# A change to a kernel

A Trainium2 kernel in raw Bass. Each change is traced through the code before it is run; then its result is given, and at the end why.

## The inputs

The reference program's inputs, by name, type and shape:

~~~text
x: float32 [3125, 256]
src: int32 [50000]
dst: int32 [50000]
edge_weight: float32 [50000]
L0_gnn_fc_w: float32 [3, 256, 256]
L0_gnn_fc_b: float32 [3, 256]
L0_gnn_ch_w: float32 [3, 4, 64, 64]
L0_gnn_ch_b: float32 [3, 4, 64]
L0_gnn_mlp_w: float32 [256, 768]
L0_gnn_mlp_b: float32 [256]
L1_gnn_theta_w: float32 [256, 256]
L1_gnn_theta_b: float32 [256]
L1_gnn_phi_w: float32 [256, 256]
L1_gnn_phi_b: float32 [256]
L2_gnn_W: float32 [256, 256]
L2_gnn_a_left: float32 [8, 32]
L2_gnn_a_right: float32 [8, 32]
L3_gnn_thetas: float32 [3, 256, 256]
L3_gnn_phis: float32 [3, 256, 256]
L3_gnn_gammas: float32 [3, 256]
L3_gnn_betas: float32 [3, 256]
~~~

## The kernel

This version passes the check below. Parts that the changes do not touch are left out, as marked.

~~~python
import concourse.bass as bass
from concourse import mybir
from contextlib import ExitStack, contextmanager
F32 = mybir.dt.float32
BF16 = mybir.dt.bfloat16
F16 = mybir.dt.float16
I32 = mybir.dt.int32
ALU = mybir.AluOpType
ACT = mybir.ActivationFunctionType
AX = mybir.AxisListType
ds = bass.ds
P = 128
N = 3125
E = 50000
D = 256
NT = (N + P - 1) // P
NP = NT * P
LAST = N - (NT - 1) * P
GT = 4
NG = -(-E // (P * GT))
SETS = 6
DEEP = 2 * SETS
ET = NG * GT
EP = ET * P
CHAIN = ET
# ... lines 26 to 28 left out
HEADS = 8
TW = D + HEADS
RW = D + 2 * HEADS
# ... lines 32 to 36 left out
LAYERS = 3
# ... lines 38 to 42 left out
        self.eng, self.sem, self.n, self.turn, self.per, self.at = eng, sem, 0, 0, 0, 0
# ... lines 44 to 61 left out
        self.turn, self.per, self.n = 0, 0, start + turns * per
# ... lines 63 to 78 left out
class Gathered:
    def __init__(self, sem):
        self.sem, self.before = sem, 0
    def arrived(self, eng, dmas):
        eng.wait_ge(self.sem, dmas * 16 + self.before)
    def close(self, dmas):
        self.before += 16 * dmas
class Stage:
# ... lines 87 to 89 left out
    def sem(self, name):
        self.sems.append(self.stack.enter_context(self.nc.semaphore(f"{self.name}_{name}")))
        return self.sems[-1]
# ... lines 93 to 96 left out
        before, Stage.used = Stage.used, sorted(s.num for s in self.sems)
# ... lines 98 to 109 left out
def build(nc, a, out):
    top = ExitStack()
    Stage.used = []
    with top:
# ... lines 114 to 118 left out
        def carve(base, *wanted):
            at, made = 0, []
            for shape, dt in wanted:
                n = 1
                for k in shape:
                    n *= k
                words = n if dt in (F32, I32) else -(-n // 2)
                v = base[:, at:at + words]
                if dt != F32:
                    v = v.bitcast(dt)
                names = "abcd"[:len(shape)]
                if len(shape) > 1:
                    v = v.rearrange(f"p ({' '.join(names)}) -> p {' '.join(names)}", **dict(zip(names, shape)))
                made.append(v)
                at += words
            assert at <= base.shape[1], (at, base.shape)
            return made
        X = sb("X", [P, NT, D])
        ARENA = sb("ARENA", [P, NT * 3 * RW])
        AGW_BASE = ARENA[:, 0:NT * RW]
        AGW = AGW_BASE.rearrange("p (t d) -> p t d", d=RW)
        AGG = AGW[:, :, 0:D]
        C = ARENA[:, NT * RW:NT * 2 * RW].rearrange("p (t d) -> p t d", d=RW)
        YBASE = ARENA[:, NT * 2 * RW:NT * 3 * RW]
# ... lines 143 to 153 left out
        HB = 14
# ... lines 155 to 163 left out
        NST, LOWE = sb("NST", [P, ET]), sb("LOWE", [P, ET])
# ... lines 165 to 170 left out
        before = sb("before", [P, P])
# ... lines 172 to 174 left out
        GW = sb("GW", [P, LAYERS, 2, D])
        GB = sb("GB", [P, LAYERS, D])
        TURNED = sb("TURNED", [P, (3 * LAYERS + 3) * 2 * D])
        MW, TH1, DF1, W2, TH3, DF3 = carve(TURNED, ((LAYERS, 2, D), F32), *[((2, D), F32)] * 3, *[((LAYERS, 2, D), F32)] * 2)
# ... lines 179 to 183 left out
        SRCI, BYSRC = sb("SRCI", [P, ET], I32), sb("BYSRC", [P, ET], I32)
# ... lines 185 to 214 left out
        def setup():
            whole, part = E // CHAIN, E % CHAIN
# ... lines 217 to 227 left out
            steps = ET // HB
            half = steps // 2
            u = NODE_UNROLL
            with Stage(nc, "set") as st:
# ... lines 232 to 234 left out
                (zeroed, filled, prev_in, padded, blank, src_in, dst_in, w_in, gcn_in, x_in, rest_in, cast_dst,
                 hot_sem, made, held, summed, wide, gw_made, gw_moved, chain,
                 spread_sem, picked, rooted, masks, xturned, xt, product, scaled, done, stored, row_stored) = (st.sem(n) for n in names)
# ... lines 238 to 242 left out
                def _(eng):
# ... lines 244 to 261 left out
                    eng.memset(misc[0:1, 0:RW], 0.0).then_inc(zeroed, 1)
                    eng.memset(low_sent, LOW).then_inc(zeroed, 1)
                    eng.wait_ge(zeroed, 8)
                    eng.memset(sent[0:1, D + HEADS:RW], LOW).then_inc(zeroed, 1)
# ... lines 266 to 271 left out
                def _(eng):
                    def edges(columns, flat, sem):
                        eng.dma_start(columns[0:whole, :], flat[0:whole * CHAIN].rearrange("(p t) -> p t", t=CHAIN)).then_inc(sem, 16)
                        eng.dma_start(columns[whole:whole + 1, 0:part], flat[whole * CHAIN:E].rearrange("(o t) -> o t", o=1)).then_inc(sem, 16)
# ... lines 276 to 309 left out
                    for k in range(NT // u):
                        eng.wait_ge(done, (k + 1) * u)
                        eng.dma_start(T[k * u * P:(k + 1) * u * P, :].rearrange("(t p) d -> p t d", p=P),
                                      AGG[:, k * u:(k + 1) * u, :]).then_inc(stored, 16)
# ... lines 314 to 318 left out
                def _(eng):
# ... lines 320 to 359 left out
                    def multiply(t, slot, _):
                        eng.wait_ge(xt, t + 1)
                        if t < 4:
                            eng.wait_ge(held, steps + 2)
                            eng.wait_ge(gw_moved, 2 * LAYERS)
                        else:
                            eng.wait_ge(scaled, t - 3)
                        for k in range(2):
                            last = eng.matmul(wide_ps[:, t % 4, 0:D], XT[:, slot, k * P:(k + 1) * P], GW[:, 0, k, :],
                                              start=k == 0, stop=k == 1)
                        last.then_inc(product, 1)
                    pipelined(NT, u, eng, (turn, 2), (multiply, 0), flat=True)
                @block.vector
                def _(eng):
                    c = Count(eng, chain)
                    eng.memset(SRCI[pads, part:ET], N).then_inc(padded, 1)
                    eng.memset(dst_i[pads, part:ET], N).then_inc(padded, 1)
                    eng.memset(WE[pads, part:ET], 0.0).then_inc(padded, 1)
# ... lines 378 to 406 left out
                    eng.wait_ge(summed, steps + 1)
# ... lines 408 to 437 left out
                def _(eng):
                    eng.wait_ge(dst_in, 32)
                    eng.wait_ge(padded, 4)
                    eng.activation(DSTF[:, :], dst_i, ACT.Copy).then_inc(cast_dst, 1)
                    eng.sem_inc(held, 2)
                    def hold(first, turns):
                        with eng.Fori(0, turns) as i:
                            for b in range(2):
                                n = i * 2 + (first + b)
                                eng.wait_ge(made, n + 3)
                                eng.activation(HIST[0:HI, ds(n * HB, HB), :],
                                               wide_ps[0:HI, b, 0:HB * LO].rearrange("p (k l) -> p k l", l=LO), ACT.Copy).then_inc(held, 1)
                    hold(0, half // 2)
                    for l in range(LAYERS):
                        eng.wait_ge(gw_made, 2 * l + 1)
                        eng.activation(GW[:, l], wide_ps[:, 2, :].rearrange("p (k d) -> p k d", k=2), ACT.Copy).then_inc(gw_moved, 1)
                        eng.wait_ge(gw_made, 2 * l + 2)
                        eng.activation(GB[:, l, :], wide_ps[:, 3, 0:D], ACT.Copy).then_inc(gw_moved, 1)
# ... lines 456 to 458 left out
                    def take(t, slot, _):
# ... lines 460 to 462 left out
                        eng.activation(XT[:, slot, :], cols[:, t % 3, 0:D], ACT.Copy).then_inc(xt, 1)
                    def scale(t, slot, _):
# ... lines 465 to 469 left out
                        eng.activation(TMP[:, slot, :], wide_ps[:, t % 4, 0:D], ACT.Copy, scale=norm_out[:, t:t + 1]).then_inc(scaled, 1)
# ... lines 471 to 504 left out
        def mark(eng, first, flag, marked):
            for t in range(NT):
                eng.indirect_dma_start(flag, bass.IndirectOffsetOnAxis(ap=first[:, t:t + 1], axis=0),
                                       ones[:, 0:1], None, bounds_check=EP - 1, oob_is_err=False).then_inc(marked.sem, 16)
        def numbers_and_weights_beside(st, name):
            names = ("dhot", "dmade", "raw_in", "ph3_in", "ready", "wmade", "wmoved", "chain", "summed", "above", "spread",
                     "picked", "rooted", "over", "reached")
            (dhot, dmade, raw_in, ph3_in, ready, wmade, wmoved, chain, summed, above, spread_sem,
             picked, rooted, over, reached) = (st.sem(f"side_{n}") for n in names)
# ... lines 514 to 525 left out
            steps = NT // u
# ... lines 527 to 556 left out
            def on_vector(eng):
# ... lines 558 to 573 left out
                def chains(n, w, i):
# ... lines 575 to 585 left out
                    if i == steps:
                        eng.wait_ge(over, done + steps)
# ... lines 588 to 598 left out
                    if i == steps + 2:
                        eng.wait_ge(over, done + steps + 1)
# ... lines 601 to 653 left out
            def on_tensor(eng):
                def extras(g, q, turn):
# ... lines 656 to 670 left out
                    if chain_step(g) is not None:
# ... lines 672 to 680 left out
                        if i == steps + 1:
                            eng.wait_ge(reached, done + steps + 1)
# ... lines 683 to 696 left out
            def on_scalar(eng):
                def extras(g, q, turn):
                    j = turn_of(g - 1)
                    if j is not None:
                        eng.wait_ge(wmade, j + 1)
                        eng.activation(turns[j][1], wp[:, :].rearrange("p (k d) -> p k d", k=2), ACT.Copy).then_inc(wmoved, 1)
# ... lines 703 to 707 left out
        RANKS = ET // RB // 2
        def rank_beside(layer):
            first = (layer - 1) * RANKS
            steps = RANKS
            def beside(st, name):
                names = ("hot", "flipped", "taken", "met", "passed", "ranked")
                hot, flipped, taken, met, passed, ranked = (st.sem(n) for n in names)
# ... lines 715 to 718 left out
                def at(phase, fn):
# ... lines 720 to 723 left out
                def on_vector(eng):
                    eng.sem_inc(ranked, 2)
                    def one_hots(k, b):
# ... lines 727 to 729 left out
                    def places(k, b):
# ... lines 731 to 739 left out
                        eng.tensor_tensor(pos[:, ds((k + first) * RB, RB)], rank[:, 1, :], rank[:, 0, :], ALU.subtract).then_inc(ranked, 1)
# ... lines 741 to 761 left out
                def on_scalar(eng):
                    eng.sem_inc(taken, 1)
                    def take(k, b):
# ... lines 765 to 768 left out
                        eng.activation(rank_tf[0:HI, b, :], turned_hot[0:HI, 0, :], ACT.Copy).then_inc(taken, 1)
# ... lines 770 to 772 left out
        def order_beside(st, name):
            payload, placed, opened, summed, digits_chain = (st.sem(n) for n in ("payload", "placed", "opened", "summed", "digits"))
# ... lines 775 to 781 left out
            def on_vector(eng):
# ... lines 783 to 788 left out
                def one_hots(g, q, turn):
# ... lines 790 to 839 left out
        def node_products(name, stage, w1, out1, w2=None, out2=None, gather=None, table=None, table2=None, scatter=None, marks=None,
# ... lines 841 to 843 left out
            with Stage(nc, name) as st:
                names = ("staged", "turned", "xt", "made", "moved", "done", "chain", "passed", "stored", "selected", "crossed", "mended",
                         "ends_turned", "carried")
                staged, turned, xt, made, moved, done, chain, passed, stored, selected, crossed, mended, ends_turned, carried = (st.sem(n) for n in names)
                got = gathered[0:NT // u]
                if norm is not None:
                    added, aggregated, rooted, factors, apart = (
                        st.sem(n) for n in ("added", "aggregated", "rooted", "factors", "apart"))
# ... lines 852 to 857 left out
                if gather is not None or scatter is not None or marks is not None:
                    @block.gpsimd
                    def _(eng):
                        if gather is not None:
                            rows, index = gather
                            for t in range(NT):
                                got[t % u].arrived(eng, t // u)
                                eng.indirect_dma_start(AGG[:, t, :], None, rows,
                                                       bass.IndirectOffsetOnAxis(ap=index[:, t:t + 1], axis=0)).then_inc(got[t % u].sem, 16)
                        if marks is not None:
                            mark(eng, *marks, scatter_sem)
                        if scatter is not None:
                            source, rows, index = scatter
                            for t in range(NT):
                                eng.wait_ge(done, u + t + 1)
                                eng.indirect_dma_start(rows, bass.IndirectOffsetOnAxis(ap=index[:, t:t + 1], axis=0),
                                                       source[:, t, :], None, bounds_check=EP - 1, oob_is_err=False).then_inc(scatter_sem.sem, 16)
# ... lines 875 to 877 left out
                def _(eng):
# ... lines 879 to 917 left out
                    def ahead(t, slot, turn):
                        if gather is not None:
                            got[slot].arrived(eng, turn + 1)
                            eng.wait_ge(crossed, t + (u + 1))
                            eng.tensor_tensor(tile_of(AGG, t), xps[:, t % 2, 0:D], tile_of(AGG, t), ALU.add).then_inc(mended, 1)
# ... lines 923 to 974 left out
                def _(eng):
                    eng.sem_inc(xt, u)
                    if crossing:
                        eng.wait_ge(ends_turned, 2)
                        eng.activation(CARRY, mps[:, 1, 0:D], ACT.Copy).then_inc(carried, 1)
                    def ahead(t, slot, _):
                        eng.wait_ge(turned, t + (u + 1))
                        eng.wait_ge(made_free, t + 1)
                        eng.activation(C[:, t, 0:D] if keep_turned else XT[:, slot, :], tps[:, t % 2, 0:D], ACT.Copy).then_inc(xt, 1)
# ... lines 984 to 992 left out
                    def keep(t, slot, _):
                        eng.wait_ge(factors, t * 2 + 2)
                        eng.activation(tile_of(X, t), tile_of(X, t), ACT.Identity,
                                       bias=shift[:, slot:slot + 1], scale=factor[:, slot:slot + 1]).then_inc(staged, 1)
# ... lines 997 to 1017 left out
        def stage_gcn(layer):
            def stage(eng, t, slot, chain, staged):
                eng.scalar_tensor_tensor(TMP2[:, slot, :], tile_of(AGG, t), norm_in[:, ds(t, 1)], CHB[:, layer, :],
# ... lines 1021 to 1024 left out
        def gcn_table(layer):
            def out1(eng, t, slot, ps):
                return eng.activation(TMP[:, slot, :], ps, ACT.Copy, scale=norm_out[:, ds(t, 1)])
            def out2(eng, t, slot, ps, done):
                eng.tensor_tensor(tile_of(X, t), ps[:, D:2 * D], tile_of(X, t), ALU.add)
                eng.scalar_tensor_tensor(tile_of(AGG, t), GB[:, layer, :], norm_out[:, ds(t, 1)], TMP[:, slot, :],
                                         ALU.mult, ALU.add).then_inc(done, 1)
            return out1, out2
        def nothing_beside(st, name):
            return {}
        def edge_pass(name, index, ops, mask, weighted, beside=nothing_beside, picks=()):
            op0, op1 = ops
            sets = SETS if weighted or picks else DEEP
            U = 2 * sets
            more, = carve(AGW_BASE, ((SETS * GT, D), F32))
            def slot(g, k):
                at = g % sets * GT + k
# ... lines 1042 to 1048 stand in the diff
                got = gathered[0:sets]
                stored = [st.sem(f"stored{b}") for b in range(OB // 2)]
                moved, linked = (st.sem(n) for n in ("moved", "linked"))
                if weighted:
# ... lines 1053 to 1058 stand in the diff
                flat = side.get("flat", True)
                def beside_on(engine, eng):
                    return side[engine](eng) if engine in side else ([], [])
                block = st.block()
                @block.sync
                def _(eng):
                    def store(g, q, turn):
                        if g % 2:
                            eng.wait_ge(linked, g * GT + (GT + 8))
                            pair = O[:, g % OB - 1:g % OB + 1, :, :].rearrange("p g k d -> p (g k) d")
                            eng.dma_start(PRC[:, (g - 1) * GT:(g + 1) * GT, :], pair).then_inc(stored[g % OB // 2], 16)
                    early, late = beside_on("sync", eng)
                    pipelined(NG, U, eng, *early, (store, 0), *late, flat=flat)
                    for b in range(OB // 2):
                        eng.wait_ge(stored[b], 16 * -(-(NG // 2 - b) // (OB // 2)))
                @block.gpsimd
                def _(eng):
                    for g in range(NG):
                        q = g % sets
                        if g >= sets and weighted:
# ... lines 1079 to 1081 left out
                        for k in range(GT - (g in pick_of)):
                            t = g * GT + k
                            eng.indirect_dma_start(slot(g, k), None, T,
                                                   bass.IndirectOffsetOnAxis(ap=index[:, t:t + 1], axis=0)).then_inc(got[q].sem, 16)
                @block.tensor
                def _(eng):
                    def spread_nodes(i):
                        if i < len(picks):
                            eng.wait_ge(laid, i + 1)
                            if i >= 2:
                                eng.wait_ge(hots, (i - 1) * BITS)
                            eng.matmul(rows_ps[:, i % 2, 0:P], ones[:, :], diag[:, i % 2, :], start=True, stop=True).then_inc(spread, 1)
                    def pick(g, q, turn):
                        if g not in pick_of:
                            return
                        i = pick_of[g]
# ... lines 1098 to 1110 stand in the diff
                    if steps:
                        pipelined(NG, U, eng, *steps, flat=flat)
                    if "tensor_end" in side:
                        side["tensor_end"](eng)
                @block.scalar
                def _(eng):
                    def move(g, q, turn):
                        got[g % sets].arrived(eng, dmas(g))
                        for h in range(2):
                            eng.wait_ge(linked, g * GT + (2 * h + 2))
                            bank = mv[:, 2 * (q % 2) + h, :]
                            for k in range(2):
# ... lines 1123 to 1130 stand in the diff
                def _(eng):
                    eng.sem_inc(linked, 8)
                    def link(g, q, turn):
                        for k in range(GT):
                            if k == 0 and g >= OB and g % 2 == 0:
                                eng.wait_ge(stored[g % OB // 2], g // OB * 16)
                            if not weighted:
                                if k == 0:
                                    got[g % sets].arrived(eng, dmas(g))
                                here = slot(g, k)
                                if k == GT - 1 and g in pick_of:
                                    eng.wait_ge(used, (pick_of[g] + 1) * BITS)
                                    here = made_ps[:, pick_of[g] % 4, 0:D]
# ... lines 1144 to 1153 left out
                    def lay_out(g, q, turn):
                        if g in pick_of:
# ... lines 1156 to 1158 left out
                            eng.tensor_scalar(diag[:, i % 2, :], ident[:, :], node_of[:, g:g + 1], None, ALU.mult).then_inc(laid, 1)
                    def one_hots(g, q, turn):
                        if g in pick_of:
                            i = pick_of[g]
                            eng.wait_ge(spread, i + 1)
                            for c in range(BITS):
                                if i >= 2:
                                    eng.wait_ge(used, (i - 2) * BITS + c + 1)
                                at = slice(c * CH, (c + 1) * CH)
                                eng.tensor_tensor(hot_rows[:, i % 2, at, :], rows_ps[:, i % 2, 0:P].unsqueeze(1).broadcast_to([P, CH, P]),
                                                  key[:, at].unsqueeze(2).broadcast_to([P, CH, P]), ALU.is_equal).then_inc(hots, 1)
                    if picks:
# ... lines 1171 to 1177 stand in the diff
                        side["vector_end"](eng)
            for q in range(sets):
                got[q].close(dmas(NG - 1 - (NG - 1 - q) % sets))
        CT = C[:, :, 0:D].rearrange("p t (k n) -> p t k n", k=2)
        BNS, BMV, BF = sb("BNS", [P, 2, 7, 6]), sb("BMV", [P, 2, 2]), sb("BF", [P, 2, 2])
        def batch_norm(name, layer, gather, w1=None, table=None, out_rows=None):
            u = NODE_UNROLL
            SELS, CARRY, HALVES = carve(GBASE, ((u, P), F32), ((D,), F32), ((2, P), F32))
            with Stage(nc, name) as st:
                names = ("chain", "selected", "crossed", "mended", "ends_turned", "carried", "turned", "evicted", "rooted", "normed",
                         "made", "moved", "stored", "spread", "rooted_rows", "scaled_rows", "done")
                (chain, selected, crossed, mended, ends_turned, carried, turned, evicted, rooted, normed,
                 made, moved, stored, spread, rooted_rows, scaled_rows, done) = (st.sem(n) for n in names)
# ... lines 1191 to 1195 left out
                def _(eng):
                    rows, index = gather
                    for t in range(NT):
                        got[t % u].arrived(eng, t // u)
                        eng.indirect_dma_start(AGG[:, t, :], None, rows,
                                               bass.IndirectOffsetOnAxis(ap=index[:, t:t + 1], axis=0)).then_inc(got[t % u].sem, 16)
                @block.tensor
                def _(eng):
# ... lines 1204 to 1212 left out
                    def turn(t):
# ... lines 1214 to 1217 left out
                        for k in range(2):
                            at = slice(k * P, (k + 1) * P)
                            eng.matmul(tps[:, t % 2, at], AGG[0:n, t, at], ident[0:n, :], start=True, stop=False)
                            last = eng.matmul(tps[:, t % 2, at], C[0:n, t, at], ident[0:n, :], start=False, stop=True)
# ... lines 1222 to 1239 left out
                def _(eng):
                    eng.wait_ge(ends_turned, 2)
                    eng.activation(CARRY, ps[:, 1, 0:D], ACT.Copy).then_inc(carried, 1)
# ... lines 1243 to 1248 left out
                    for c in range(NT // u):
                        for k in range(2):
                            tiles = CT[:, c * u:(c + 1) * u, k, :]
                            eng.activation(tiles, tiles, ACT.Relu, bias=BF[:, k, 1:2], scale=BF[:, k, 0:1]).then_inc(normed, 1)
                    if w1 is None:
                        for c in range(NT // u):
                            at = slice(c * u, (c + 1) * u)
                            eng.wait_ge(spread, c + 1)
                            eng.activation(RST[:, at], RST[:, at], ACT.Sqrt).then_inc(rooted_rows, 1)
                            eng.wait_ge(scaled_rows, c + 1)
                            for t in range(c * u, (c + 1) * u):
                                eng.activation(X[:, t, :], X[:, t, :], ACT.Identity, bias=NMR[:, t:t + 1], scale=RST[:, t:t + 1]).then_inc(done, 1)
                @block.vector
                def _(eng):
# ... lines 1263 to 1295 left out
                    c.link(eng.tensor_tensor(BF[:, :, 1], BETT[:, 2 * layer:2 * layer + 2], BF[:, :, 1], ALU.subtract))
                    eng.sem_inc(rooted, 1)
                    if w1 is not None:
                        for t in range(NT):
                            eng.wait_ge(made, t + 1)
                            eng.tensor_copy(AGG[:, t, :], ps[:, t % 4, 0:D]).then_inc(moved, 1)
                        return
                    def rows_of(k):
# ... lines 1304 to 1313 left out
                        at = slice(k * u, (k + 1) * u)
                        c.link(eng.tensor_scalar(RST[:, at], MV[:, at, 1], EPS, None, ALU.add))
                        eng.sem_inc(spread, 1)
                    def factors_of(k):
                        at = slice(k * u, (k + 1) * u)
                        eng.wait_ge(rooted_rows, k + 1)
                        c.link(eng.reciprocal(RST[:, at], RST[:, at]))
                        c.link(eng.scalar_tensor_tensor(NMR[:, at], MV[:, at, 0], -1.0, RST[:, at], ALU.mult, ALU.mult))
# ... lines 1322 to 1328 left out
                def _(eng):
                    for k in range(NT // u):
                        if w1 is not None:
                            eng.wait_ge(moved, (k + 1) * u)
                            eng.dma_start(table[k * u * P:(k + 1) * u * P, :].rearrange("(t p) d -> p t d", p=P),
                                          AGG[:, k * u:(k + 1) * u, :]).then_inc(stored, 16)
# ... lines 1335 to 1341 left out
            for g in got:
                g.close(u)
        def all_beside(*parts):
            def beside(st, name):
                sides = [part(st, name) for part in parts]
                def steps_on(engine):
                    def steps(eng):
                        lists = [side[engine](eng) for side in sides if engine in side]
                        return [x for early, _ in lists for x in early], [x for _, late in lists for x in late]
                    return steps
                ends = {k: side[k] for side in sides for k in side if k.endswith("_end")}
                return dict({engine: steps_on(engine) for engine in ("vector", "tensor", "scalar", "sync")}, **ends)
            return beside
        def own_term_beside(w, bias=None):
            def beside(st, name):
                made, moved = st.sem("own_made"), st.sem("own_moved")
                own = st.stack.enter_context(nc.psum_tensor(f"{name}_own", [P, 2, 512], F32))
                def on_tensor(eng):
                    def multiply(g, q, turn):
                        if g < NT:
                            if g >= 2:
                                eng.wait_ge(moved, g - 1)
                            for k in range(2):
                                last = eng.matmul(own[:, g % 2, 0:D], CT[:, g, k, :], w[:, k, :], start=k == 0, stop=k == 1 and bias is None)
                            if bias is not None:
                                last = eng.matmul(own[:, g % 2, 0:D], ones[0:1, :], bias[0:1, :], start=False, stop=True)
                            last.then_inc(made, 1)
                    return [], [(multiply, 0)]
                def on_scalar(eng):
                    def move(g, q, turn):
                        if g < NT:
                            eng.wait_ge(made, g + 1)
                            eng.activation(C[:, g, 0:D], own[:, g % 2, 0:D], ACT.Copy).then_inc(moved, 1)
                    return [], [(move, 0)]
                return dict(tensor=on_tensor, scalar=on_scalar)
            return beside
        def copy_to(dst):
            def out1(eng, t, slot, ps):
                return eng.activation(tile_of(dst, t), ps, ACT.Copy)
            return out1
        def flow_l0():
            for l in range(LAYERS):
                edge_pass(f"e{l}", SRCI, (ALU.mult, ALU.add), NST, True, rank_beside(l) if l else numbers_and_weights_beside)
                if l < LAYERS - 1:
                    out1, out2 = gcn_table(l + 1)
                    node_products(f"n{l + 1}", stage_gcn(l), GW[:, l + 1], out1, MW[:, l], out2,
                                  gather=(PR, end_sum), table=(AGG, T), crossing=0)
                else:
                    def out1(eng, t, slot, ps):
                        return eng.activation(TMP[:, slot, :], ps, ACT.Copy)
# ... lines 1392 to 1394 left out
        def flow_l1():
            def add_bias(eng, t):
                return eng.tensor_tensor(tile_of(X, t), tile_of(X, t), MB[:, :], ALU.add)
            node_products("n4", None, DF1, copy_to(AGG), table=(AGG, T), norm=(add_bias,), marks=(first_src, flag_src),
                          keep_turned=True)
            edge_pass("e3", SRCI, (ALU.add, ALU.max), LOWE, False, all_beside(order_beside, own_term_beside(TH1, B1)))
        def attention_pass():
            W1, W2_ = BT + 1, BT + 2
            raw = YBASE[:, 0:ET * HEADS]
            HW = HEADS * W2_
            ER, WL, WM, EM, run, zed, lrelu, score, prob, DEN, low_by, same_by, scaled_row, first_i, er_first = carve(
                AGW_BASE, ((ET + 2, HEADS), F32), ((NB, W2_), F32), ((NB, W2_), F32), ((2, 2, HW), F32), ((HW,), F32),
# ... lines 1407 to 1411 left out
            with Stage(nc, "att") as st:
                got = gathered[0:SETS]
                stored = [st.sem(f"stored{b}") for b in range(OB)]
                names = ("raw_in", "first", "er_in", "flags_in", "masks", "packed", "chain", "scored", "expd", "dens", "rowed", "weighed", "linked",
                         "dens_in", "rescaled", "made")
                (raw_in, first, er_in, flags_in, masks, packed, chain, scored, expd, dens, rowed, weighed, linked,
                 dens_in, rescaled, made) = (st.sem(n) for n in names)
# ... lines 1419 to 1422 left out
                def _(eng):
                    eng.dma_start(raw, ERE.rearrange("(p c) h -> p (c h)", p=P)).then_inc(raw_in, 16)
                    eng.wait_ge(masks, 1)
                    eng.dma_start(LOWE[:, :], flag_src.rearrange("(p c) o -> p (c o)", p=P)).then_inc(flags_in, 16)
# ... lines 1427 to 1432 left out
                    for k in range(OB):
                        eng.wait_ge(stored[k], 16 * -(-(NG - k) // OB))
                @block.gpsimd
                def _(eng):
                    eng.wait_ge(first, 1)
                    eng.indirect_dma_start(er_first, None, ERT, bass.IndirectOffsetOnAxis(ap=first_i, axis=0)).then_inc(er_in, 16)
                    for g in range(NG):
# ... lines 1440 to 1442 left out
                        for k in range(GT):
                            t = g * GT + k
                            eng.indirect_dma_start(G[:, q * GT + k, :], None, T2,
                                                   bass.IndirectOffsetOnAxis(ap=SRCI[:, t:t + 1], axis=0)).then_inc(got[q].sem, 16)
                @block.scalar
                def _(eng):
                    def pack(b, q, turn):
# ... lines 1450 to 1454 left out
                        for window, by in ((WL, low_by[:, q % 2, 0:HW]), (WM, same_by[:, q % 2, :])):
                            eng.activation(heads(by), window[:, ds(b, 1), :].broadcast_to([P, HEADS, W2_]), ACT.Copy)
# ... lines 1457 to 1460 left out
                        eng.activation(heads(EM[:, q % 2, 0])[:, :, 1:W1], rows.rearrange("p t h -> p h t"), ACT.Copy).then_inc(packed, 1)
# ... lines 1462 to 1469 left out
                    def rows_of_block(b, q, turn):
# ... lines 1471 to 1475 left out
                        eng.activation(OA[:, q % 2, :, TW:RW], heads(EM[:, q % 2, 1])[:, :, 1:W1].rearrange("p h t -> p t h"), ACT.Copy).then_inc(rowed, 1)
                    pipelined(NB, U, eng, (pack, 1), (exps, 1), (rows_of_block, 0), flat=True)
                @block.vector
                def _(eng):
# ... lines 1480 to 1500 left out
                    def soft(b, q, turn):
# ... lines 1502 to 1522 left out
                        eng.tensor_tensor(score[:, i], lrelu[:, 0], lrelu[:, 1], ALU.subtract).then_inc(scored, 1)
# ... lines 1524 to 1575 left out
        def attention_nodes(w1, table):
            u = NODE_UNROLL
            ONE = 4 * u
            with Stage(nc, "comb") as st:
# ... lines 1580 to 1582 left out
                (chain, expd, scored, turned, back, maxed, weights, weighted, selected, crossed, filled,
                 weighed, pooled, spread, rooted_rows, scaled_rows, staged, xturned, xt, made, moved, moved_last,
                 stored) = (st.sem(n) for n in names)
# ... lines 1586 to 1605 left out
                def _(eng):
                    for t in range(NT):
                        got = gathered[t // u]
                        eng.indirect_dma_start(YW[:, t, :], None, PA, bass.IndirectOffsetOnAxis(ap=end_sum[:, t:t + 1], axis=0)).then_inc(got.sem, 16)
# ... lines 1610 to 1615 left out
                def _(eng):
                    eng.transpose(t8[H8, 0:P], ENDS_A[:, TW:RW], ident[:, :]).then_inc(turned, 1)
                    eng.wait_ge(maxed, 2)
                    eng.transpose(tk, S8[H8, 1, :], ident[H8, H8]).then_inc(back, 1)
                    eng.wait_ge(weighted, 3)
                    for t in range(NT):
# ... lines 1622 to 1625 left out
                        eng.matmul(across[:, t % 3, TW:RW], SELS[:, t % RING, 1, :], ends[:, TW:RW], start=True, stop=True).then_inc(crossed, 1)
# ... lines 1627 to 1644 left out
                def _(eng):
                    eng.wait_ge(weights, 1)
                    eng.activation(zc[:, 3], zc[:, 2], ACT.Exp).then_inc(weights, 1)
                    for t in range(NT):
                        eng.wait_ge(crossed, t + 1)
                        eng.activation(AGW[:, t, 0:TW], across[:, t % 3, 0:TW], ACT.Copy).then_inc(filled, 1)
                        eng.activation(AGW[:, t, TW:RW], across[:, t % 3, TW:RW], ACT.Identity, bias=ALONE[:, 0, t:t + 1]).then_inc(filled, 1)
# ... lines 1652 to 1657 left out
                    def evict(t):
                        eng.wait_ge(made, t + 1)
                        eng.activation(AGG[:, t, :], mps[:, t % 2, 0:D], ACT.Copy).then_inc(moved, 1)
                    square_roots(0)
                    square_roots(1)
                    for k in range(NT // u):
                        eng.wait_ge(scaled_rows, k + 1)
                        for t in range(k * u, (k + 1) * u):
                            eng.activation(X[:, t, :], X[:, t, :], ACT.Identity, bias=NMR[:, t:t + 1], scale=RST[:, t:t + 1]).then_inc(staged, 1)
                        for t in range(k * u, (k + 1) * u):
                            eng.wait_ge(xturned, t + 1)
                            eng.activation(C[:, t, 0:D], tps[:, t % 2, 0:D], ACT.Copy).then_inc(xt, 1)
# ... lines 1670 to 1674 left out
                def _(eng):
# ... lines 1676 to 1687 left out
                    eng.tensor_tensor(ends[:, 0:D].rearrange("p (h d) -> p h d", h=HEADS), ENDS_A[:, 0:D].rearrange("p (h d) -> p h d", h=HEADS),
                                      zc[:, 3].unsqueeze(2).broadcast_to([P, HEADS, D // HEADS]), ALU.mult).then_inc(weighted, 1)
                    eng.tensor_tensor(ends[:, D:TW], ENDS_A[:, D:TW], zc[:, 3], ALU.mult).then_inc(weighted, 1)
                    eng.tensor_copy(ends[:, TW:RW], tk).then_inc(weighted, 1)
# ... lines 1692 to 1696 left out
                    def scores(k):
# ... lines 1698 to 1707 left out
                        c.link(eng.tensor_tensor(z_[:, :, T], l_[:, :, T], top_[:, T].unsqueeze(1).broadcast_to([P, 3, u, HEADS]), ALU.subtract))
# ... lines 1709 to 1760 left out
                    for t in range(ONE, NT):
                        eng.wait_ge(made, t + 1)
                        eng.tensor_copy(AGG[:, t, :], mps[:, t % 2, 0:D]).then_inc(moved_last, 1)
                @block.sync
                def _(eng):
                    for k in range(NT // u):
# ... lines 1767 to 1770 left out
                        eng.dma_start(table[k * u * P:(k + 1) * u * P, :].rearrange("(t p) d -> p t d", p=P),
                                      AGG[:, k * u:(k + 1) * u, :]).then_inc(stored, 16)
                    eng.wait_ge(stored, NT // u * 16)
            for k in range(NT // u):
                gathered[k].close(u)
        def flow_l2():
            def out2(eng, t, slot, ps, done):
                eng.tensor_copy(tile_of(C[:, :, D:RW], t), ps[:, D:D + 2 * HEADS]).then_inc(done, 1)
            def own_term(eng, t):
                return eng.tensor_tensor(tile_of(AGG, t), tile_of(C[:, :, 0:D], t), tile_of(AGG, t), ALU.add)
            def positive(eng, t):
                return eng.scalar_tensor_tensor(tile_of(X, t), tile_of(AGG, t), 0.0, tile_of(X, t), ALU.max, ALU.add)
            node_products("n5", None, W2, copy_to(C[:, :, 0:D]), WA, out2, table=(C[:, :, 0:TW], T2), table2=(C[:, :, TW:RW], ERT),
# ... lines 1784 to 1790 stand in the diff
                if l < LAYERS - 1:
                    batch_norm(f"bn{l}", l, (PR, end_src), w1=TH3[:, l + 1], table=T)
                else:
                    batch_norm(f"bn{l}", l, (PR, end_src), out_rows=out)
        setup()
        flow_l0()
        flow_l1()
        flow_l2()
        flow_l3()
INPUTS = ["x", "src", "dst", "edge_weight",
          "L0_gnn_fc_w", "L0_gnn_fc_b", "L0_gnn_ch_w", "L0_gnn_ch_b", "L0_gnn_mlp_w", "L0_gnn_mlp_b",
          "L1_gnn_theta_w", "L1_gnn_theta_b", "L1_gnn_phi_w", "L1_gnn_phi_b",
          "L2_gnn_W", "L2_gnn_a_left", "L2_gnn_a_right",
# ... lines 1804 to 1818 left out
~~~

## The check

Each version is built for the chip and then run in the instruction-level simulator with its race detector on. The run must end, and the outputs must be finite and agree with the reference within bounds. A version can fail by a data race, a semaphore race, a deadlock, NaN or inf, wrong values, a read of memory that it has not written, or a refusal by the build. The simulator fills memory that was never written with NaN and refuses most reads of bytes that still belong to an earlier tile.

## Change 1, to the kernel above

~~~diff
--- before.py
+++ after.py
@@ -1042,7 +1042,12 @@
                 return G[:, at, 0:D] if at < SETS * GT else more[:, at - SETS * GT, :]
             pick_of = {g: i for i, g in enumerate(picks)}
             CH, BITS = 5, NT // 5
-            hot_rows, diag, node_of, key = carve(YBASE, ((2, NT, P), F32), ((2, P), F32), ((NG,), F32), ((NT,), F32))
+            high, hot_rows, diag, node_of, key = carve(YBASE, ((NT, D), BF16), ((2, NT, P), BF16), ((2, P), F32), ((NG,), F32), ((NT,), F32))
+            SPLIT, RES = 3, GW[:, :, :, :].rearrange("p l k d -> p (l k) d")
+            def split_tiles(g):
+                return range(g * SPLIT, min((g + 1) * SPLIT, NT))
+            def lower(j):
+                return AGW_BASE[:, j * RW:j * RW + D].bitcast(BF16).rearrange("p (k d) -> p k d", k=2)
             def dmas(g):
                 return sum(GT - (k in pick_of) for k in range(g % sets, g + 1, sets))
             with Stage(nc, name) as st:
@@ -1053,6 +1058,7 @@
                     mv = st.stack.enter_context(nc.psum_tensor(f"{name}_mv", [P, 4, 2 * D], F32))
                 if picks:
                     keyed, laid, spread, hots, used = (st.sem(n) for n in ("keyed", "laid", "spread", "hots", "used"))
+                    highs, rests, mids, lows = (st.sem(n) for n in ("highs", "rests", "mids", "lows"))
                     rows_ps = st.stack.enter_context(nc.psum_tensor(f"{name}_pr", [P, 2, 512], F32))
                     made_ps = st.stack.enter_context(nc.psum_tensor(f"{name}_pm", [P, 4, 512], F32))
                 side = beside(st, name)
@@ -1098,13 +1104,17 @@
                         if i == 0:
                             spread_nodes(0)
                         spread_nodes(i + 1)
+                        if i == 0:
+                            eng.wait_ge(lows, NT)
                         if i >= 4:
                             eng.wait_ge(linked, (picks[i - 4] + 1) * GT + 8)
                         for c in range(BITS):
                             eng.wait_ge(hots, i * BITS + c + 1)
                             for j in range(c * CH, (c + 1) * CH):
                                 n = P if j < NT - 1 else LAST
-                                last = eng.matmul(made_ps[:, i % 4, 0:D], hot_rows[0:n, i % 2, j, :], AGG[0:n, j, :], start=j == 0, stop=j == NT - 1)
+                                for k, part in enumerate((high[0:n, j, :], lower(j)[0:n, 0, :], lower(j)[0:n, 1, :])):
+                                    last = eng.matmul(made_ps[:, i % 4, 0:D], hot_rows[0:n, i % 2, j, :], part,
+                                                      start=j == 0 and k == 0, stop=j == NT - 1 and k == 2)
                             last.then_inc(used, 1)
                     early, late = beside_on("tensor", eng)
                     steps = [*early, *([(pick, 0)] if picks else []), *late]
@@ -1123,8 +1133,16 @@
                                 last = eng.activation(bank[:, k * D:(k + 1) * D], slot(g, 2 * h + k), ACT.Copy,
                                                       scale=WE[:, ds(g * GT + (2 * h + k), 1)])
                             last.then_inc(moved, 1)
+                    def take_high(g, q, turn):
+                        for j in split_tiles(g):
+                            eng.activation(high[:, j, :], AGG[:, j, :], ACT.Copy).then_inc(highs, 1)
+                    def take_middle(g, q, turn):
+                        for j in split_tiles(g):
+                            eng.wait_ge(rests, j + 1)
+                            eng.activation(lower(j)[:, 0, :], RES[:, j % (2 * SPLIT), :], ACT.Copy).then_inc(mids, 1)
                     early, late = beside_on("scalar", eng)
-                    steps = [*early, *([(move, 0)] if weighted else []), *late]
+                    splitting = [(take_high, 2), (take_middle, 1)] if picks else []
+                    steps = [*early, *splitting, *([(move, 0)] if weighted else []), *late]
                     if steps:
                         pipelined(NG, U, eng, *steps, flat=flat)
                 @block.vector
@@ -1171,7 +1189,17 @@
                         eng.tensor_copy(node_of[:, :], index.rearrange("p (g k) -> p g k", k=GT)[:, :, GT - 1]).then_inc(keyed, 1)
                         eng.tensor_scalar(key[:, :], iota_b[:, 0:NT], float(P), iota_p[:, 0:1], ALU.mult, ALU.add).then_inc(keyed, 1)
                         eng.wait_ge(keyed, 2)
-                    picking = [(lay_out, 7), (one_hots, 5)] if picks else []
+                    def take_rest(g, q, turn):
+                        for j in split_tiles(g):
+                            eng.wait_ge(highs, j + 1)
+                            if j >= 2 * SPLIT:
+                                eng.wait_ge(lows, j - 2 * SPLIT + 1)
+                            eng.tensor_tensor(RES[:, j % (2 * SPLIT), :], AGG[:, j, :], high[:, j, :], ALU.subtract).then_inc(rests, 1)
+                    def take_low(g, q, turn):
+                        for j in split_tiles(g):
+                            eng.wait_ge(mids, j + 1)
+                            eng.tensor_tensor(lower(j)[:, 1, :], RES[:, j % (2 * SPLIT), :], lower(j)[:, 0, :], ALU.subtract).then_inc(lows, 1)
+                    picking = [(take_rest, 1), (take_low, 0), (lay_out, 7), (one_hots, 5)] if picks else []
                     early, late = beside_on("vector", eng)
                     pipelined(NG, U, eng, *early, *picking, (link, 0), *late, flat=flat, head=0 if flat else U)
                     if "vector_end" in side:
@@ -1784,7 +1812,7 @@
                           scatter=(C[:, :, TW:RW], ERE, first_dst), gather=(PR, end_max), norm=(own_term, positive), crossing=1)
             attention_pass()
             attention_nodes(TH3[:, 0], T)
-        PICKS = [g for g in range(NG) if g * 28 // NG != (g - 1) * 28 // NG]
+        PICKS = [9 + i * 87 // 37 for i in range(38)]
         def flow_l3():
             for l in range(LAYERS):
                 edge_pass(f"e{5 + l}", BYSRC, (ALU.add, ALU.max), LOWE, False, own_term_beside(DF3[:, l]), picks=PICKS)
~~~

### Trace

1. The diff in order.
 - YBASE carve: `high` (25×256 BF16) is new and `hot_rows` becomes BF16. `SPLIT` is 3, `RES` views GW as six 256-word slots, and `lower(j)` is a BF16 view of words j*272..j*272+255 of AGW_BASE.
 - Four new semaphores: `highs, rests, mids, lows`.
 - Tensor: `pick` waits for `lows` 25 at i == 0, and three BF16 matmuls replace one F32 matmul per tile.
 - Scalar: `take_high` at offset 2 and `take_middle` at offset 1 stand before the side's steps.
 - Vector: `take_rest` at 1 and `take_low` at 0 stand before `lay_out` and `one_hots`.
 - PICKS: 38 groups, from 9 to 96.

2. Space. NT = 25, NG = 98, RW = 272, so YBASE has 6800 words. The carve takes 3200 + 3200 + 256 + 98 + 25 = 6779 words, and the assert holds. `high` ends at word 3200, where `hot_rows` begins. PSUM is unchanged: rows_ps 2, made_ps 4 and own 2 give 8 banks.

3. Does `lower(j)` alias live data? AGG tile j is AGW_BASE words j*272..j*272+255, the same bytes. AGG[:, j] is read by `take_high`, then by `take_rest`, which waits for `highs` j+1. The first overwrite is `take_middle`, behind `wait_ge(rests, j + 1)`. `take_low` writes the upper half after `mids` j+1. With picks, `sets` is 6, so `slot` has at < 24 and never reaches `more` in AGW_BASE. `batch_norm` later refills AGG from PR. The overwrite is ordered.

4. Who writes the new operands? AGG was filled over all 128 partitions by the previous stage, since the whole tile is stored to the table. In tile 24 the matmul uses rows 0:53 only. GW's last printed use is in `flow_l0`. RES slot j % 6 is rewritten at j = 6 behind `lows` 1, which follows both the middle read and the low read of j = 0. No unwritten byte is found.

5. Legality and values. The matmul operands are both BF16 and the output is F32 PSUM. Each output stays in one bank, at 256 columns. `start` is set only at j == 0, k == 0 and `stop` only at j == 24, k == 2, so the group accumulates 75 products. Three 8-bit pieces carry an F32 significand and the one-hot is exact in BF16, so the values stay close to F32.

6. Offsets of `pipelined`. Its body is left out, but the printed uses fix the sense: `(turn, 2), (multiply, 0)` puts turn ahead, and `take_high` must precede `take_middle`. Step s therefore calls each function with g = s + offset, in list order. `own_term_beside` gives no "flat", so flat is True and g is a plain integer. `split_tiles(0)` is 0..2, `split_tiles(4)` is 12..14, `split_tiles(8)` is 24 alone, and g ≥ 9 is empty.

7. First trips. Scalar runs `take_high(0)` at step -2. At step -1 it runs `take_high(1)` and then `take_middle(0)`, which needs `rests` 3. Vector's `take_rest(0)` at its step -1 needs `highs` 3 and gives those. Vector step 0 runs `take_rest(1)`, then `take_low(0)`, which needs `mids` 3. At vector step 3, `take_rest(4)` reaches j = 14 and needs `lows` 9, given by `take_low(2)` at step 2. The split ring by itself moves.

8. Does the first pick fit beside it? PICKS[0] = 9. `lay_out(9)` runs at vector step 2. `one_hots(9)` runs at vector step 4, as 4 + 5 = 9, and does `eng.wait_ge(spread, i + 1)`, that is `spread` ≥ 1. The only increment of `spread` is the matmul in `spread_nodes`, and `spread_nodes(0)` is called only inside `pick` under `if i == 0`, so at tensor step 9. Vector at step 4 has completed `take_rest` up to g = 5, so `rests` can be at most 18, and it goes no further until tensor reaches step 9.

9. Can tensor reach step 9? Its list is (pick, 0), (multiply, 0). Picks below 9 return at once. `multiply(g)` for g ≥ 2 waits for `moved` ≥ g - 1: `multiply(7)` needs 6 and `multiply(8)` needs 7. No pre-increment of this `moved` is printed in `own_term_beside`, whose code is complete.

10. Can scalar give `moved` 6? That is `move(5)`, at scalar step 5. Scalar's order in that step is `take_high(7)`, `take_middle(6)`, `move(5)`. `take_middle(6)` has j = 18 first, with `wait_ge(rests, 19)`. `rests` 19 comes from `take_rest(6)`, at vector step 5. Vector is held at step 4 in `one_hots(9)`. The Trainium skill says that the ScalarE and VectorE queues are strict FIFO, so `move(5)` cannot overtake its neighbour.

11. The cycle in full: vector `one_hots(9)` waits for `spread` 1. Tensor waits in `multiply(7)` for `moved` 6, with `spread_nodes(0)` behind it. Scalar waits in `take_middle(6)` for `rests` 19. Vector would raise that in `take_rest(6)`, behind `one_hots(9)`. `moved` stands at 5, from `move(0)` to `move(4)`. Could a timing escape it? Each link is program order on one engine plus a count with a single producer, so no schedule does.

12. Why did the old numbers not close this cycle? The old PICKS had g = 0 first (0 against -1), so `spread_nodes(0)` stood at tensor step 0 before any `multiply`. Scalar then had only `move`, which waits for tensor alone. The new first pick at 9 and the new scalar wait on vector close the ring together.

13. Remaining place: `eng.wait_ge(lows, NT)` at i == 0 follows `spread_nodes(0)` and `spread_nodes(1)` and needs `take_low(8)` at vector step 8. It is never reached. Picks are 2 or 3 apart, so later `one_hots` calls need tensor a few steps ahead only.

14. Weighing: steps 3 to 5 find no unordered access, unwritten read or illegal operand. The cycle of step 11 stands on every schedule in e5, the first edge pass with picks. It depends on the unseen body of `pipelined` only through the offset meaning settled in step 6. The forecast is a deadlock.

Verdict before the run: it deadlocks (chance of passing: 6 in 100).

### Result

The version deadlocked.

~~~text
DeadlockException: Deadlock detected!
simulate(): machine quiescent with 46 timeline(s) still parked — deadlock:
  core 0 I-31964: parked on SemWait { wait: SyncWait { sync_type: semaphore, id: 162, ant_name: Some("e5_linked"), wait_mode: sem_ge_imm, wait_value: Some(32), wait_reg: None }, receive_overhead_ns: 0 }
  core 0 I-32184: parked on SemWait { wait: SyncWait { sync_type: semaphore, id: 162, ant_name: Some("e5_linked"), wait_mode: sem_ge_imm, wait_value: Some(28), wait_reg: None }, receive_overhead_ns: 8 }
  core 0 I-33237: parked on SemWait { wait: SyncWait { sync_type: semaphore, id: 199, ant_name: Some("e5_own_moved"), wait_mode: sem_ge_imm, wait_value: Some(6), wait_reg: None }, receive_overhead_ns: 29 }
  core 0 I-36550: parked on SemWait { wait: SyncWait { sync_type: semaphore, id: 179, ant_name: Some("e5_rests"), wait_mode: sem_ge_imm, wait_value: Some(19), wait_reg: None }, receive_overhead_ns: 8 }
[cut]
~~~

## Trying a fix

Steps 8 to 11 found it. `e5_own_moved` 6 is tensor in `multiply(7)`, `e5_rests` 19 is scalar in `take_middle(6)`; the `spread` line is cut. A repair must issue `spread_nodes(0)` once `lay_out(9)` can have run, but before tensor needs scalar's later steps: tensor step 4.

~~~diff
--- before.py
+++ after.py
@@ -1099,9 +1099,9 @@
                             eng.matmul(rows_ps[:, i % 2, 0:P], ones[:, :], diag[:, i % 2, :], start=True, stop=True).then_inc(spread, 1)
                     def pick(g, q, turn):
+                        if g == max(picks[0] - 5, 0):
+                            spread_nodes(0)
                         if g not in pick_of:
                             return
                         i = pick_of[g]
-                        if i == 0:
-                            spread_nodes(0)
                         spread_nodes(i + 1)
                         if i == 0:
~~~

At tensor step 4 `laid` 1 comes from vector step 2, so `one_hots(9)` is released. `one_hots(11)`, at vector step 6, still waits for tensor step 9, but `take_rest(7)` stands before it and brings `rests` to 24, enough for `move(6)` and `multiply(8)`. `lows` 25 comes before `one_hots(13)`. Counts and space are unchanged. The risk is a left-out wait in `lay_out`, or a race or value fault that the deadlock hid. Chance of passing: 84 in 100.

The patched version passed the check.

The run confirms that `spread_nodes(0)` at tensor step 4 removes the deadlock and that no second fault hid behind it; it does not test the constant 5 alone, and the patched version was not run on a chip. It is a cure: no line of the change is lost, and tensor only waits for `laid` before `multiply(4)`. The "must" in the try is too strict. By the printed waits, any tensor step from 1 to 7 would serve for `spread_nodes(0)`, and lowering the offset of `one_hots` to 1 would also remove the deadlock, with less look-ahead. Neither was run, and both rest on the left-out lines of `lay_out`.

## Why change 1 failed

The rule comes from the code: where each count has one producer and each engine keeps program order, a look-ahead wait is safe only if its producer can be reached without what stands behind that wait. The skill pages call the ScalarE and VectorE queues strict FIFO and matmuls ordered, so a chip would hang too (not run). Before the change, `PICKS` began at 0 and scalar had no wait on vector.

The trace in hindsight. The forecast was right, and steps 8 to 11 decided it. Step 6 rested on the left-out body of `pipelined`, inferring the offset meaning and the order within a step; the printed waits bear it out. The pass of the patched version, which keeps the split, the aliasing of AGG and the three BF16 matmuls, settles steps 2 to 5 for the checker only. No second fault showed.

To carry over. When a change moves the first trip that feeds a look-ahead wait, or adds a wait between engines ahead of an existing step, follow each in-order engine to the trip that produces the count and list every wait before it, side steps included.
